# A change to a kernel

A Trainium2 kernel in raw Bass. Each change is traced through the code before it is run; then its result is given, and at the end why.

## The inputs

The reference program's inputs, by name, type and shape:

~~~text
x: float32 [6250, 128]
src: int32 [106250]
dst: int32 [106250]
edge_attr_20: float32 [106250, 20]
edge_weight: float32 [106250]
L0_gnn_phi_w1: float32 [3, 256, 256]
L0_gnn_phi_b1: float32 [3, 256]
L0_gnn_phi_w2: float32 [3, 256, 128]
L0_gnn_phi_b2: float32 [3, 128]
L0_gnn_psi_w1: float32 [3, 128, 256]
L0_gnn_psi_b1: float32 [3, 256]
L0_gnn_psi_w2: float32 [3, 256, 128]
L0_gnn_psi_b2: float32 [3, 128]
L0_gnn_proj_w: float32 [128, 128]
L0_gnn_proj_b: float32 [128]
L1_gnn_W_in2f: float32 [128, 128]
L1_gnn_W_f1: float32 [20, 128]
L1_gnn_b_f1: float32 [128]
L1_gnn_W_f2: float32 [128, 128]
L1_gnn_b_f2: float32 [128]
L1_gnn_W_o1: float32 [128, 128]
L1_gnn_b_o1: float32 [128]
L1_gnn_W_o2: float32 [128, 128]
L1_gnn_b_o2: float32 [128]
~~~

## The kernel

This version passes the check below. Parts that the changes do not touch are left out, as marked.

~~~python
import numpy as np
import concourse.bass as bass
from concourse import mybir
from contextlib import ExitStack
F32 = mybir.dt.float32
BF16 = mybir.dt.bfloat16
I32 = mybir.dt.int32
ALU = mybir.AluOpType
ACT = mybir.ActivationFunctionType
P = 128
NODES, EDGES, D, H, RBF, LAYERS = 6250, 106250, 128, 256, 20, 3
TILES = 4
GROUP = TILES * P
UNROLL = 4
GROUPS = -(-EDGES // (GROUP * UNROLL)) * UNROLL
AHEAD = 4
TABLE = (GROUPS + AHEAD) * TILES
WIN = 42
WIN3 = 3 * WIN
CHUNK = 512
CHUNKS = -(-NODES // CHUNK)
NPAD = CHUNK * CHUNKS
CT = CHUNK // P
NB = -(-NODES // P)
# ... lines 25 to 28 left out
SPARE = SORTED + NB
# ... lines 30 to 35 stand in the diff
    ctx = ExitStack()
    with ctx:
        def sb(name, shape, dt=F32):
            return ctx.enter_context(nc.sbuf_tensor(name, shape, dt))
        def ps(name, shape, dt=F32):
            return ctx.enter_context(nc.psum_tensor(name, shape, dt))
        def sem(name):
            return ctx.enter_context(nc.semaphore(name))
# ... lines 44 to 49 stand in the diff
        v1 = sb("v1", [P, LAYERS, H])
        v2 = sb("v2", [P, LAYERS, 2, D])
        b1_bc = sb("b1_bc", [P, LAYERS, H])
        b2_col = sb("b2_col", [P, LAYERS])
        c1_col = sb("c1_col", [P, LAYERS, 2])
        c2_col = sb("c2_col", [P, LAYERS])
        c2_bc = sb("c2_bc", [P, D])
        pw = sb("pw", [P, D])
        pb_col = sb("pb_col", [P, 1])
# ... lines 59 to 69 left out
        ones = sb("ones", [P, P])
# ... lines 71 to 74 left out
        iota1 = sb("iota1", [P, WIN])
# ... lines 76 to 81 stand in the diff
        idx = sb("idx", [P, UNROLL * TILES], I32)
        G = sb("G", [P, UNROLL, TILES * H])
        A3 = sb("A3", [WIN3, UNROLL, H], BF16)
        hot3 = sb("hot3", [P, 2, TILES, WIN3], BF16)
        hotT = sb("hotT", [WIN3, 2, GROUP], BF16)
        hot = sb("hot", [P, UNROLL, TILES, WIN])
        M = sb("M", [P, 2, TILES * H])
        agg = sb("agg", [P, 3, NPAD])
        inv = sb("inv", [P, NPAD])
        hT = sb("hT", [P, NPAD])
# ... lines 92 to 99 left out
        m_b = G[:, 0, 0:CHUNK]
        t_b = G[:, 0, CHUNK:2 * CHUNK]
        u_b = G[:, 1, :].rearrange("p (h n) -> p h n", h=2)
        r_b = G[:, 2, 0:CHUNK]
        xres = G[:, 2, CHUNK:2 * CHUNK]
        h_b = G[:, 3, 0:CHUNK]
        x_b = G[:, 3, CHUNK:2 * CHUNK]
        xres_t = xres.rearrange("p (t d) -> p t d", d=D)
        Bst = M[:, :, 0:2 * H].rearrange("p s (t f) -> p s t f", t=2)
        Af = M[:, 0, 2 * H:4 * H].rearrange("p (t f) -> p t f", t=2)
        Ar = M[:, 1, 2 * H:4 * H].rearrange("p (t f) -> p t f", t=2)
        A3st = sb("A3st", [P, 2, 2, 3, H], BF16)
# ... lines 112 to 117 stand in the diff
            at = taken[0]
            taken[0] += n
            assert taken[0] <= 2 * NPAD
            words = zone[:, at:at + n]
            return words if dt == F32 else words.bitcast(dt)
# ... lines 123 to 128 left out
        groups_i = part(NB, I32)
        zero_list_f = part(NB + TAIL)
        col_end = part(1)
        taken[0] = 0
        fbuf = part(UNROLL * GROUP)[0:RBF, :].rearrange("p (s e) -> p s e", s=UNROLL)
# ... lines 134 to 139 stand in the diff
        iota_t = part(SORTED)
        zero_rows = part(ROW)
        zero_list = part(NB + TAIL, I32)
        node_base = part(SORTED, I32)
# ... lines 144 to 146 left out
        PX = ps("PX", [P, 4, 512])
        PO = ps("PO", [P, 2, 512])
        PT = ps("PT", [P, 2, 512])
        PTb = [PT[:, s, :].bitcast(BF16) for s in range(2)]
        tab_bank = [PO, PT]
        s_w = sem("weights_in")
        s_tab = sem("edge_tables_in")
        s_pool0 = sem("pool_constants")
# ... lines 155 to 160 stand in the diff
        s_hot = sem("hot_built")
# ... lines 162 to 167 left out
        s_acc = sem("agg_added")
        s_zero = sem("agg_zeroed")
        s_z = sem("z_ready")
        s_t = sem("vector_step")
        s_m = sem("mean_ready")
# ... lines 173 to 178 stand in the diff
        s_at = sem("A_split_step")
# ... lines 180 to 182 left out
        s_xres = sem("x_rows_in")
        s_y = sem("y_ready")
# ... lines 185 to 189 left out
        s_keep = sem("features_kept")
# ... lines 191 to 221 left out
        s_xj = sem("rows_by_edge_copied")
# ... lines 223 to 232 left out
        s_norm = sem("rows_normed")
# ... lines 234 to 239 stand in the diff
            sp.dma_start(src_t[:, :], src).then_inc(s_tab, 16)
            sp.dma_start(G[:, 0, 0:TABLE].bitcast(I32), dst).then_inc(s_tab, 16)
            sp.dma_start(hT[:, :], xT).then_inc(s_tab, 16)
            loads = [
                (w1[:, :, 0:H], phi_w1[:, 0:P, :].rearrange("l p f -> p l f")),
# ... lines 245 to 276 left out
            def stored(eng, n):
                for half in range(2):
                    eng.wait_ge(s_store[half], (n + 1) * CHUNKS * 32)
            def load_window(l, g, u):
# ... lines 281 to 285 left out
                sp.dma_start(A3[:, u, 0:width], table[bass.ds(b * 3, WIN3), :]).then_inc(s_win[u], 16)
            with nc.allow_non_contiguous_dma(reason="rows of a table"):
# ... lines 288 to 290 left out
                for l in range(LAYERS):
                    stored(sp, l)
                    for u in range(UNROLL):
                        load_window(l, u, u)
# ... lines 295 to 308 stand in the diff
                                     "(t p c) f -> p t (c f)", p=P, c=3),
                                 H3st.rearrange("p t c f -> p t (c f)")).then_inc(s_xres, 16)
                sp.dma_start(rcut_t, rcut).then_inc(s_rcut, 16)
                sp.wait_ge(s_list, 1)
                with sp.Fori(0, NB + TAIL, 1) as n:
                    at = sp.value_load(zero_list[0:1, bass.ds(n, 1)], min_val=0, max_val=SPARE + NB - 1)
                    sp.dma_start(sorted_d[bass.ds(at * GROUP, GROUP), :].rearrange("(t p) w -> p t w", p=P),
                                 zero_rows.unsqueeze(1).to_broadcast([P, TILES, ROW])).then_inc(s_clear, 16)
                def load_f(i, u):
                    g = i * UNROLL + u
                    if not (isinstance(g, int) and g < UNROLL):
                        sp.wait_ge(s_Z, g - UNROLL + 1)
# ... lines 321 to 326 stand in the diff
                with sp.Fori(1, GROUPS // UNROLL, 1) as i:
# ... lines 328 to 353 left out
        def _(pool):
# ... lines 355 to 385 left out
            def rows_in_out(l, i):
                for u in range(UNROLL):
# ... lines 388 to 395 left out
                    for j in range(TILES):
                        at = bass.IndirectOffsetOnAxis(ap=idx[:, u * TILES + j:u * TILES + j + 1], axis=0)
                        if l < LAYERS:
                            pool.indirect_dma_start(
                                out=G[:, u, j * H:(j + 1) * H], out_offset=None, in_=B_d[l][:, :], in_offset=at,
                                bounds_check=last_row, oob_is_err=False).then_inc(s_G[u], 16)
                        else:
                            pool.indirect_dma_start(
                                out=sorted_d[:, :], out_offset=at, in_=rows[:, u, j, :], in_offset=None,
                                bounds_check=last_row, oob_is_err=False).then_inc(s_G[u], 16)
            with pool.Fori(0, CHUNKS, 1) as k:
                third_part(0, k)
            for l in range(LAYERS):
                for half in range(2):
                    pool.wait_ge(s_store[half], (l + 1) * CHUNKS * 32)
# ... lines 411 to 423 stand in the diff
                pool.wait_ge(s_z, (LAYERS - 1) * CHUNKS + k + 1)
                pool.tensor_copy(agg[:, 0, chunk(k)], zeros[:, 0:1].to_broadcast([P, CHUNK])).then_inc(s_zero, 1)
            pool.iota(iota_t, pattern=[[1, SORTED]], base=0, channel_multiplier=0,
                      allow_small_or_imprecise_dtypes=True).then_inc(s_zero, 1)
            pool.memset(zero_rows, 0.0).then_inc(s_zero, 1)
            with pool.Fori(0, CHUNKS, 1) as k:
                pool.wait_ge(s_hs, 3 * k + 3)
# ... lines 431 to 436 stand in the diff
                rows_in_out(LAYERS, i)
        @block.scalar
        def _(act):
# ... lines 440 to 442 left out
            def copy_B(n, k):
                for half in range(2):
                    q = (n * CHUNKS + k) * 2 + half
                    act.wait_ge(s_at, 3 * q + 1)
                    if not (isinstance(q, int) and q < 2):
                        act.wait_ge(s_store[half], (n * CHUNKS + k) * 32)
                    act.activation(Bst[:, half, :, :], tab_bank[half][:, :, H:2 * H], ACT.Copy).then_inc(s_bev, 1)
            def hotT_copy(c, s):
# ... lines 451 to 453 left out
                act.activation(hotT[:, s, :], PTb[s][0:WIN3, 0:GROUP], ACT.Copy).then_inc(s_hotT, 1)
            def edge_step(l, g, u):
                c = l * GROUPS + g
# ... lines 457 to 465 stand in the diff
                    edge_step(l, u, u)
# ... lines 467 to 479 stand in the diff
            with act.Fori(0, CHUNKS, 1) as k:
                act.wait_ge(s_x1p, k + 1)
                act.activation(m_b, PX[:, 0, :], ACT.Copy).then_inc(s_x1T, 1)
            def softplus_parts(c, s):
                act.wait_ge(s_Z, c + 1)
                act.activation(a_b, PX[:, s, :], ACT.Abs, bias=bf1_col[:, 0:1]).then_inc(s_abs, 1)
                act.wait_ge(s_abs, c + 1)
                act.activation(e_b, a_b, ACT.Exp, scale=-1.0).then_inc(s_exp, 1)
                act.wait_ge(s_exp, c + 1)
# ... lines 489 to 509 stand in the diff
                act.wait_ge(s_oa, 3 * k + 1)
                act.activation(t_b, m_b, ACT.Exp, scale=-1.0).then_inc(s_oa, 1)
                act.wait_ge(s_oa, 3 * k + 2)
                act.activation(xres, t_b, ACT.Ln, bias=1.0).then_inc(s_oa, 1)
# ... lines 514 to 516 left out
        def _(pe):
            pe.wait_ge(s_w, 16 * (N_W + 1))
            pe.wait_ge(s_pool0, 14)
# ... lines 520 to 527 stand in the diff
                        pe.wait_ge(s_bev, q - 1)
                        pe.wait_ge(s_am, q - 1)
                    for t in range(2):
                        mm = pe.matmul(tab_bank[half][:, t, :],
                                       h_b[:, (2 * half + t) * P:(2 * half + t + 1) * P],
                                       w1[:, n, :], start=True, stop=True)
                    mm.then_inc(s_tp, 1)
            def transposes(c, s):
# ... lines 536 to 538 left out
                for j in range(TILES):
                    mm = pe.transpose(PTb[s][0:WIN3, j * P:(j + 1) * P], hot3[:, s, j, :], ident_b[:, :])
                mm.then_inc(s_tr, 1)
            def sum_messages(l, c, s, u4):
# ... lines 543 to 545 left out
                for h in range(2):
                    for j in range(TILES):
                        mm = pe.matmul(PO[:, s, h * WIN:(h + 1) * WIN],
                                       M[:, s, j * H + h * P:j * H + (h + 1) * P], hot[:, u4, j, :],
                                       start=(j == 0), stop=(j == TILES - 1))
                if l == 0:
                    for j in range(TILES):
                        mm = pe.matmul(PO[:, s, 2 * WIN:3 * WIN], ones_b[:, :],
                                       hot[:, u4, j, :].bitcast(BF16)[:, 1::2],
                                       start=(j == 0), stop=(j == TILES - 1))
                mm.then_inc(s_seg, 1)
            def edge_step(l, i, u, first=False):
# ... lines 558 to 562 left out
                for j in range(TILES):
                    mm = pe.matmul(PX[:, 2 * (u % 2) + j // 2, (j % 2) * H:(j % 2 + 1) * H],
                                   hotT[:, u % 2, j * P:(j + 1) * P], A3[:, u, :], start=True, stop=True)
                mm.then_inc(s_X, 1)
# ... lines 567 to 573 stand in the diff
            pe.wait_ge(s_bev, 2 * CHUNKS)
            pe.wait_ge(s_am, 2 * CHUNKS)
            transposes(0, 0)
            for l in range(LAYERS):
                for u in range(UNROLL):
                    edge_step(l, 0, u, first=u == 0)
                with pe.Fori(1, GROUPS // UNROLL, 1) as i:
                    for u in range(UNROLL):
                        edge_step(l, i, u)
# ... lines 583 to 612 stand in the diff
            with pe.Fori(0, CHUNKS, 1) as k:
                pe.wait_ge(s_x1, k + 1)
                for t in range(CT):
                    mm = pe.transpose(PX[:, 0, t * P:(t + 1) * P], x_b[:, t * D:(t + 1) * D], ident[:, :])
                mm.then_inc(s_x1p, 1)
                pe.wait_ge(s_x1T, k + 1)
                for t in range(CT):
                    mm = pe.matmul(PX[:, 1, t * D:(t + 1) * D], m_b[:, t * P:(t + 1) * P], win2f[:, :],
                                   start=True, stop=True)
                mm.then_inc(s_hf, 1)
            def hidden(g, s, u4, step):
                pe.wait_ge(s_f[u4], (step + 1) * 16)
# ... lines 625 to 650 left out
            def filter_step(i, u):
                g = i * UNROLL + u
                c = LAYERS * GROUPS + g
                if u == UNROLL - 1:
                    hidden(g + 1, 0, 0, i + 1)
                else:
                    hidden(g + 1, (u + 1) % 2, u + 1, i)
                pe.wait_ge(s_hotT, c + 1)
                pe.wait_ge(s_win[u], (LAYERS * (GROUPS // UNROLL) + i + 1) * 16)
                if not (isinstance(g, int) and g < 2):
                    pe.wait_ge(s_xj, g - 1)
                    pe.wait_ge(s_prod, g - 1)
                for j in range(TILES):
                    mm = pe.matmul(PO[:, u % 2, j * D:(j + 1) * D], hotT[:, u % 2, j * P:(j + 1) * P],
                                   A3[:, u, 0:D], start=True, stop=True)
                mm.then_inc(s_X, 1)
                transposes(c + 1, (u + 1) % 2)
                pe.wait_ge(s_sp, g + 1)
                pe.matmul(PX[:, 2 + u % 2, :].rearrange("p (t d) -> p t d", d=D), ones_b[:, :],
                          bf2_3[:, :].unsqueeze(1).to_broadcast([P, TILES, D]),
                          start=True, stop=True, skip_group_check=True)
                for j in range(TILES):
                    mm = pe.matmul(PX[:, 2 + u % 2, j * D:(j + 1) * D], sp_b[:, u % 2, j * P:(j + 1) * P],
                                   wf2[:, :], start=False, stop=True, skip_group_check=True)
                mm.then_inc(s_Y, 1)
# ... lines 676 to 708 left out
        def _(dve):
# ... lines 710 to 722 left out
            dve.tensor_copy(idx[:, :], src_t[:, 0:UNROLL * TILES]).then_inc(s_idx, 2)
# ... lines 724 to 734 left out
            after_bf2(dve.scalar_tensor_tensor(out=bf2_3[:, :], in0=left, scalar=ident[:, 2:3], in1=chosen,
                                               op0=ALU.mult, op1=ALU.add))
            dve.wait_ge(s_bb, 1)
            bases = PX[:, 0, 0:GROUPS + AHEAD]
            dve.tensor_copy(base_i[:, :], bases[0:1, :]).then_inc(s_c, 1)
# ... lines 740 to 749 stand in the diff
                    q = tt * 2 + half
                    dve.wait_ge(s_tp, q + 1)
                    dve.tensor_tensor(out=Af, in0=tab_bank[half][:, :, 0:H],
                                      in1=b1_bc[:, n:n + 1, :].to_broadcast([P, 2, H]), op=ALU.add).then_inc(s_at, 1)
                    if not (isinstance(q, int) and q < 2):
                        dve.wait_ge(s_store[half], tt * 32)
                    dve.wait_ge(s_at, q * 3 + 1)
                    dve.tensor_copy(A3st[:, half, :, 0, :], Af).then_inc(s_at, 1)
                    dve.wait_ge(s_at, q * 3 + 2)
                    if not (isinstance(q, int) and q < 1):
                        dve.wait_ge(s_lo, q)
                    dve.tensor_tensor(out=Ar, in0=Af, in1=A3st[:, half, :, 0, :], op=ALU.subtract).then_inc(s_at, 1)
                    dve.wait_ge(s_at, q * 3 + 3)
                    dve.tensor_copy(A3st[:, half, :, 1, :], Ar).then_inc(s_am, 1)
            def build_hot(c, g, s, u4, sums=True):
# ... lines 765 to 768 left out
                for j in range(TILES):
# ... lines 770 to 772 left out
                    last = dve.tensor_scalar(hot3[:, s, j, :], iota3[:, :], col, None, ALU.is_equal)
# ... lines 774 to 802 left out
            def statistics(k, n):
                for t in range(CT):
                    last = dve.bn_stats(st4[:, t, :], y_b[:, t * D:(t + 1) * D])
                last.then_inc(s_bn, 1)
                dve.wait_ge(s_bn, 2 * n + 1)
                dve.tensor_copy(stats[:, bass.ds(k * CT, CT), :], st4[:, :, :])
                dve.tensor_copy(inv[:, chunk(k)], y_b).then_inc(s_bn, 1)
                dve.wait_ge(s_bn, 2 * n + 2)
            def inverse_std(n):
# ... lines 812 to 822 left out
                dve.tensor_tensor(out=veps[:, :], in0=veps[:, :], in1=std[:, :], op=ALU.add).then_inc(s_var, 1)
# ... lines 824 to 827 left out
                dve.tensor_tensor(out=rstd[:, :], in0=rstd[:, :], in1=veps[:, :], op=ALU.mult).then_inc(s_nt, 1)
                dve.wait_ge(s_nt, b + 6)
                dve.tensor_tensor(out=rstd[:, :], in0=rstd[:, :], in1=std[:, :], op=ALU.add).then_inc(s_nt, 1)
                dve.wait_ge(s_nt, b + 7)
                dve.tensor_scalar(rstd[:, :], rstd[:, :], 0.5, None, ALU.mult).then_inc(s_nt, 1)
# ... lines 833 to 835 left out
            def normalise(k, tiles):
                for t in range(tiles):
                    row = inv[:, bass.ds((k * CT + t) * D, D)]
# ... lines 839 to 849 stand in the diff
            for l in range(LAYERS):
# ... lines 851 to 855 left out
                with dve.Fori(1, GROUPS // UNROLL, 1) as i:
                    for u in range(UNROLL):
# ... lines 858 to 900 stand in the diff
                dve.wait_ge(s_nx, k + 1)
                dve.tensor_copy(x_b, inv[:, chunk(k)]).then_inc(s_x1, 1)
                hf = PX[:, 1, :].rearrange("p (t d) -> p t d", d=D)
                dve.wait_ge(s_hf, k + 1)
                dve.wait_ge(s_xres, (CHUNKS + k) * 16)
# ... lines 906 to 910 left out
            def shifted_softplus(c, s):
# ... lines 912 to 914 left out
                dve.tensor_scalar(q_b, PX[:, s, :], bf1_col[:, 0:1], 0.0, ALU.add, ALU.max).then_inc(s_q, 1)
# ... lines 916 to 1007 left out
            def filter_step(i, u):
                g = i * UNROLL + u
                c = LAYERS * GROUPS + g
                landed = (LAYERS * (GROUPS // UNROLL) + i) * TILES * 16
                if u % 2 == 0:
                    dve.wait_ge(s_G[u], landed)
                    dve.wait_ge(s_G[u + 1], landed)
                    dve.tensor_copy(idx[:, u * TILES:(u + 2) * TILES],
                                    place_i[:, bass.ds(g * TILES, 2 * TILES)]).then_inc(s_idx, 1)
                build_hot(c + 2, g + 2, u % 2, 0, sums=False)
                shifted_softplus(g + 1, (u + 1) % 2)
                dve.wait_ge(s_xj, g + 1)
                dve.wait_ge(s_Y, g + 1)
                for j in range(TILES):
                    t = bass.ds(g * TILES + j, 1)
                    dve.scalar_tensor_tensor(out=rows[:, u, j, 0:D], in0=xj_b[:, u % 2, j * D:(j + 1) * D],
                                             scalar=rcut_t[:, t], in1=PX[:, 2 + u % 2, j * D:(j + 1) * D],
                                             op0=ALU.mult, op1=ALU.mult)
# ... lines 1026 to 1031 stand in the diff
            with dve.Fori(1, GROUPS // UNROLL, 1) as i:
                for u in range(UNROLL):
                    filter_step(i, u)
            def sorted_step(i, u, first=False):
# ... lines 1036 to 1039 left out
                dve.tensor_tensor(out=hot128[:, u % 2, :, :],
                                  in0=iota_t[:, 0:P].unsqueeze(1).to_broadcast([P, TILES, P]),
                                  in1=rows[:, u, :, D:ROW].to_broadcast([P, TILES, P]),
                                  op=ALU.is_equal).then_inc(s_hot128, 1)
# ... lines 1044 to 1117 left out
~~~

## The check

Each version is built for the chip and then run in the instruction-level simulator with its race detector on. The run must end, and the outputs must be finite and agree with the reference within bounds. A version can fail by a data race, a semaphore race, a deadlock, NaN or inf, wrong values, a read of memory that it has not written, or a refusal by the build. The simulator fills memory that was never written with NaN and refuses most reads of bytes that still belong to an earlier tile.

## Change 1, to the kernel above

~~~diff
--- before.py
+++ after.py
@@ -30,6 +30,7 @@
 ROW = D + 1
 LOG2 = float(np.log(2.0))
 EPS = 1e-5
+EDGE_TILES = GROUPS * TILES
 FULL_TILES, REST = NODES // P, NODES % P
 def build(nc, xT, xN, src, dst, rcut, fT, phi_w1, phi_b1, phi_w2, phi_b2, psi_w1, psi_b1, psi_w2,
           psi_b2, psi_b2_last, proj_w, proj_b, w_in2f, w_f1, b_f1, w_f2, b_f2, w_o1, b_o1, w_o2, b_o2, out):
@@ -44,6 +45,7 @@
         B_d = [nc.dram_tensor(f"B_table{l}", [NPAD, H], F32, kind="Internal").ap() for l in range(LAYERS)]
         A3_d = [nc.dram_tensor(f"A_table{l}", [NPAD * 3, H], BF16, kind="Internal").ap() for l in range(LAYERS)]
         hf3_d = nc.dram_tensor("filter_table", [NPAD * 3, D], BF16, kind="Internal").ap()
+        hf_edge_d = nc.dram_tensor("filter_rows_by_edge", [EDGE_TILES * P, D], F32, kind="Internal").ap()
         sorted_d = nc.dram_tensor("sorted_messages", [(SPARE + NB) * GROUP, ROW], F32, kind="Internal").ap()
         w1 = sb("w1", [P, LAYERS, 2 * H])
         w2 = sb("w2", [P, LAYERS, 2, D])
@@ -76,6 +78,10 @@
         src_t = sb("src_t", [P, TABLE], I32)
         dst_f = sb("dst_f", [P, TABLE])
         base_i = sb("base_i", [1, GROUPS + AHEAD], I32)
+        outside = sb("outside", [P, 1])
+        outside_i = sb("outside_i", [P, 1], I32)
+        far_i = sb("far_i", [P, 3], I32)
+        far_f = sb("far_f", [P, 4])
         iota_b = sb("iota_b", [P, NB])
         below = sb("below", [P, P], BF16)
         not_below = sb("not_below", [P, P], BF16)
@@ -112,6 +118,13 @@
         H3st = A3st[:, 0, :, :, :].rearrange("p t c f -> p (t c f)").rearrange(
             "p (t c f) -> p t c f", t=CT, c=3)
         y_b = x_b
+        far_B = G[:, 0, 0:H]
+        far_A3 = G[:, 1, 0:3 * H // 2].bitcast(BF16).rearrange("p (c f) -> p c f", c=3)
+        far_hf3 = G[:, 1, 0:3 * D // 2].bitcast(BF16).rearrange("p (c f) -> p c f", c=3)
+        far_hot = G[:, 2, 0:CHUNK]
+        far_iota = G[:, 3, 0:CHUNK]
+        far_m = M[:, 0, 0:H]
+        far_hf = M[:, 0, 0:D]
         zone = agg[:, 1:3, :].rearrange("p a n -> p (a n)")
         taken = [0]
         def part(n, dt=F32):
@@ -134,6 +147,7 @@
         a_b, e_b, l_b, q_b = part(GROUP), part(GROUP), part(GROUP), part(GROUP)
         sp_b = part(2 * GROUP).rearrange("p (s e) -> p s e", s=2)
         xj_b = part(2 * GROUP).rearrange("p (s e) -> p s e", s=2)
+        xj_far = part(GROUP)
         rcut_t = part(TABLE)
         loc_f = part(GROUPS * TILES)
         place_i = part(GROUPS * TILES, I32)
@@ -155,6 +169,19 @@
         s_c = sem("vector_constants")
         s_bb = sem("bases_spread")
         s_bf2 = sem("bias_split_step")
+        s_os = sem("outside_step")
+        s_osum = sem("outside_summed")
+        s_far_dst = sem("far_dst_in")
+        s_far_idx = sem("far_indices")
+        s_far_rows = sem("far_rows_gathered")
+        s_far_step = sem("far_message_step")
+        s_far_hot = sem("far_hot_built")
+        s_far_seg = sem("far_summed")
+        s_far_acc = sem("far_added")
+        s_far_iota = sem("far_iota")
+        s_far_hf = sem("far_filter_rows")
+        s_far_out = sem("far_filter_rows_out")
+        s_far_xj = sem("far_rows_back")
         s_idx = sem("indices_staged")
         s_G = [sem(f"rows_gathered{i}") for i in range(UNROLL)]
         s_win = [sem(f"window_in{i}") for i in range(UNROLL)]
@@ -173,6 +200,8 @@
         s_u = sem("u_ready")
         s_ur = sem("u_relu")
         s_v = sem("v_ready")
+        s_x0 = sem("x_chunk_copied")
+        s_r = sem("psi_relu_ready")
         s_h = sem("h_ready")
         s_tp = sem("table_product")
         s_bev = sem("B_rows_copied")
@@ -234,6 +263,9 @@
         s_out = sem("rows_out")
         N_W = 24
         block = ctx.enter_context(nc.Block())
+        def any_outside(eng):
+            eng.wait_ge(s_os, 6)
+            return eng.value_load(outside_i[0:1, 0:1], min_val=0, max_val=P * TABLE) > 0
         chunk = lambda k: bass.ds(k * CHUNK, CHUNK)
         @block.sync
         def _(sp):
@@ -295,14 +327,22 @@
                     with sp.Fori(1, GROUPS // UNROLL, 1) as i:
                         for u in range(UNROLL):
                             load_window(l, i * UNROLL + u, u)
+                    with sp.If(any_outside(sp)):
+                        sp.wait_ge(s_acc, (l + 1) * GROUPS)
+                        with sp.Fori(1, EDGE_TILES + 1, 1) as t:
+                            sp.wait_ge(s_far_idx, l * EDGE_TILES + t)
+                            sp.dma_start(far_i[:, 0:1], dst[:, bass.ds(t - 1, 1)]).then_inc(s_far_dst, 16)
                     if l < LAYERS - 1:
                         with sp.Fori(0, CHUNKS, 1) as k:
                             store_tables(l + 1, k)
                 sp.wait_ge(s_acc, LAYERS * GROUPS)
-                with sp.Fori(0, CHUNKS, 1) as k:
-                    sp.wait_ge(s_m, (LAYERS - 1) * CHUNKS + k + 1)
+                def load_x_rows(k):
                     sp.dma_start(xres.rearrange("p (t d) -> p t d", d=D),
                                  xN[chunk(k), :].rearrange("(t p) d -> p t d", p=P)).then_inc(s_xres, 16)
+                load_x_rows(0)
+                with sp.Fori(1, CHUNKS, 1) as k:
+                    sp.wait_ge(s_y, k)
+                    load_x_rows(k)
                 with sp.Fori(0, CHUNKS, 1) as k:
                     sp.wait_ge(s_hlo, k + 1)
                     sp.dma_start(hf3_d[bass.ds(k * CHUNK * 3, CHUNK * 3), :].rearrange(
@@ -321,6 +361,12 @@
                     sp.dma_start(fbuf[:, u, :], fT[:, bass.ds(g * GROUP, GROUP)]).then_inc(s_f[u], 16)
                 sp.wait_ge(s_xres, 32 * CHUNKS)
                 sp.wait_ge(s_place, 1)
+                with sp.If(any_outside(sp)):
+                    with sp.Fori(1, EDGE_TILES + 1, 1) as t:
+                        sp.wait_ge(s_far_idx, LAYERS * EDGE_TILES + t)
+                        sp.dma_start(far_i[:, 0:1], dst[:, bass.ds(t - 1, 1)]).then_inc(s_far_dst, 16)
+                        sp.wait_ge(s_far_hf, t)
+                        sp.dma_start(hf_edge_d[bass.ds((t - 1) * P, P), :], far_hf).then_inc(s_far_out, 16)
                 for u in range(UNROLL):
                     load_f(0, u)
                     load_window(LAYERS, u, u)
@@ -411,13 +457,29 @@
                 rows_in_out(l, 0)
                 with pool.Fori(1, GROUPS // UNROLL, 1) as i:
                     rows_in_out(l, i)
+                with pool.If(any_outside(pool)):
+                    pool.wait_ge(s_acc, (l + 1) * GROUPS)
+                    pool.iota(far_iota, pattern=[[1, CHUNK]], base=0, channel_multiplier=0,
+                              allow_small_or_imprecise_dtypes=True).then_inc(s_far_iota, 1)
+                    with pool.Fori(0, EDGE_TILES, 1) as t:
+                        pool.wait_ge(s_far_idx, l * EDGE_TILES + t + 2)
+                        pool.reg_add(last_row, row_before, 1)
+                        pool.indirect_dma_start(
+                            out=far_B, out_offset=None, in_=B_d[l][:, :],
+                            in_offset=bass.IndirectOffsetOnAxis(ap=far_i[:, 2:3], axis=0),
+                            bounds_check=last_row, oob_is_err=False).then_inc(s_far_rows, 16)
+                        pool.indirect_dma_start(
+                            out=far_A3.rearrange("p c f -> p (c f)"), out_offset=None,
+                            in_=A3_d[l].rearrange("(n c) f -> n (c f)", c=3),
+                            in_offset=bass.IndirectOffsetOnAxis(ap=far_i[:, 1:2], axis=0),
+                            bounds_check=last_row, oob_is_err=False).then_inc(s_far_rows, 16)
                 if l < LAYERS - 1:
                     with pool.Fori(0, CHUNKS, 1) as k:
                         pool.wait_ge(s_z, l * CHUNKS + k + 1)
                         pool.tensor_copy(agg[:, 0, chunk(k)], zeros[:, 0:1].to_broadcast([P, CHUNK])).then_inc(s_zero, 1)
                         pool.tensor_copy(agg[:, 1, chunk(k)], zeros[:, 0:1].to_broadcast([P, CHUNK])).then_inc(s_zero, 1)
                         if l == 0:
-                            pool.wait_ge(s_h, CHUNKS + k + 1)
+                            pool.wait_ge(s_h, k + 1)
                             pool.tensor_copy(hT[:, chunk(k)], h_b).then_inc(s_keep, 1)
                         third_part(l + 1, k)
             with pool.Fori(0, CHUNKS, 1) as k:
@@ -431,6 +493,16 @@
                 pool.tensor_tensor(out=H3st[:, :, 2, :], in0=xres_t, in1=H3st[:, :, 1, :],
                                    op=ALU.subtract).then_inc(s_hlo, 1)
             pool.wait_ge(s_clear, 16 * (NB + TAIL))
+            with pool.If(any_outside(pool)):
+                pool.wait_ge(s_xres, 32 * CHUNKS)
+                with pool.Fori(0, EDGE_TILES, 1) as t:
+                    pool.wait_ge(s_far_idx, LAYERS * EDGE_TILES + t + 2)
+                    pool.reg_add(last_row, row_before, 1)
+                    pool.indirect_dma_start(
+                        out=far_hf3.rearrange("p c f -> p (c f)"), out_offset=None,
+                        in_=hf3_d.rearrange("(n c) f -> n (c f)", c=3),
+                        in_offset=bass.IndirectOffsetOnAxis(ap=far_i[:, 1:2], axis=0),
+                        bounds_check=last_row, oob_is_err=False).then_inc(s_far_rows, 16)
             pool.reg_mov(row_before, (SPARE + NB) * GROUP - 2)
             rows_in_out(LAYERS, 0)
             with pool.Fori(1, GROUPS // UNROLL, 1) as i:
@@ -457,9 +529,23 @@
                 hotT_copy(c + 1, (u + 1) % 2)
                 act.wait_ge(s_add, c + 1)
                 act.activation(M[:, u % 2, :], M[:, u % 2, :], ACT.Relu).then_inc(s_M, 1)
+            def node_step(l, k, first=False):
+                kk = l * CHUNKS + k
+                act.wait_ge(s_u, kk + 1)
+                act.activation(u_b[:, 0, :], PX[:, 1, :], ACT.Relu, bias=c1_col[:, l, 0:1]).then_inc(s_ur, 1)
+                act.activation(u_b[:, 1, :], PX[:, 2, :], ACT.Relu, bias=c1_col[:, l, 1:2]).then_inc(s_ur, 1)
+                if l < LAYERS - 1 and not first:
+                    copy_B(l + 1, k - 1)
+            act.wait_ge(s_tab, 48)
+            act.activation(h_b, hT[:, 0:CHUNK], ACT.Copy).then_inc(s_x0, 1)
+            act.wait_ge(s_tp, 2)
+            act.activation(h_b, hT[:, CHUNK:2 * CHUNK], ACT.Copy).then_inc(s_x0, 1)
             copy_B(0, 0)
-            with act.Fori(1, CHUNKS, 1) as k:
+            with act.Fori(1, CHUNKS - 1, 1) as k:
+                act.wait_ge(s_tp, 2 * k + 2)
+                act.activation(h_b, hT[:, bass.ds((k + 1) * CHUNK, CHUNK)], ACT.Copy).then_inc(s_x0, 1)
                 copy_B(0, k)
+            copy_B(0, CHUNKS - 1)
             hotT_copy(0, 0)
             for l in range(LAYERS):
                 for u in range(UNROLL):
@@ -467,13 +553,11 @@
                 with act.Fori(1, GROUPS // UNROLL, 1) as i:
                     for u in range(UNROLL):
                         edge_step(l, i * UNROLL + u, u)
-                with act.Fori(0, CHUNKS, 1) as k:
-                    kk = l * CHUNKS + k
-                    act.wait_ge(s_u, kk + 1)
-                    act.activation(u_b[:, 0, :], PX[:, 1, :], ACT.Relu, bias=c1_col[:, l, 0:1]).then_inc(s_ur, 1)
-                    act.activation(u_b[:, 1, :], PX[:, 2, :], ACT.Relu, bias=c1_col[:, l, 1:2]).then_inc(s_ur, 1)
-                    if l < LAYERS - 1:
-                        copy_B(l + 1, k)
+                node_step(l, 0, first=True)
+                with act.Fori(1, CHUNKS, 1) as k:
+                    node_step(l, k)
+                if l < LAYERS - 1:
+                    copy_B(l + 1, CHUNKS - 1)
             act.wait_ge(s_var, 1)
             act.activation(std[:, :], veps[:, :], ACT.Sqrt).then_inc(s_std, 1)
             act.preload_act_table_set("natural_log_exp_and_others")
@@ -489,21 +573,38 @@
                 if not (isinstance(c, int) and c < 1):
                     act.wait_ge(s_sp, c)
                 act.activation(l_b, e_b, ACT.Ln, bias=1.0).then_inc(s_ln, 1)
-            def filter_step(i, u):
+            def filter_step(i, u, far=False):
                 g = i * UNROLL + u
                 hotT_copy(LAYERS * GROUPS + g + 1, (u + 1) % 2)
                 act.wait_ge(s_X, LAYERS * GROUPS + g + 1)
                 if not (isinstance(g, int) and g < 2):
                     act.wait_ge(s_prod, g - 1)
-                act.activation(xj_b[:, u % 2, :], PO[:, u % 2, :], ACT.Copy).then_inc(s_xj, 1)
+                if far:
+                    if not (isinstance(g, int) and g < 1):
+                        act.wait_ge(s_xj, g)
+                    act.dma_start(xj_far.rearrange("p (t d) -> p t d", d=D),
+                                  hf_edge_d[bass.ds(g * GROUP, GROUP), :].rearrange(
+                                      "(t p) d -> p t d", p=P)).then_inc(s_far_xj, 16)
+                    act.wait_ge(s_far_xj, (g + 1) * 16)
+                    act.activation(xj_b[:, u % 2, :], xj_far, ACT.Copy).then_inc(s_xj, 1)
+                else:
+                    act.activation(xj_b[:, u % 2, :], PO[:, u % 2, :], ACT.Copy).then_inc(s_xj, 1)
                 softplus_parts(g + 1, (u + 1) % 2)
             act.wait_ge(s_place, 1)
             softplus_parts(0, 0)
-            for u in range(UNROLL):
-                filter_step(0, u)
-            with act.Fori(1, GROUPS // UNROLL, 1) as i:
+            with act.If(any_outside(act)):
+                act.wait_ge(s_far_out, 16 * EDGE_TILES)
                 for u in range(UNROLL):
-                    filter_step(i, u)
+                    filter_step(0, u, far=True)
+                with act.Fori(1, GROUPS // UNROLL, 1) as i:
+                    for u in range(UNROLL):
+                        filter_step(i, u, far=True)
+            with act.Else():
+                for u in range(UNROLL):
+                    filter_step(0, u)
+                with act.Fori(1, GROUPS // UNROLL, 1) as i:
+                    for u in range(UNROLL):
+                        filter_step(i, u)
             with act.Fori(0, CHUNKS, 1) as k:
                 act.wait_ge(s_o1, k + 1)
                 act.activation(m_b, PX[:, 0, :], ACT.Abs, bias=bo1_col[:, 0:1]).then_inc(s_oa, 1)
@@ -520,8 +621,13 @@
             pe.wait_ge(s_c, 3)
             last = pe.matmul(PX[:, 0, 0:GROUPS + AHEAD], first_row[:, :], dst_f[:, 0:TABLE:TILES],
                              start=True, stop=True).then_inc(s_bb, 1)
+            pe.wait_ge(s_os, 5)
+            pe.matmul(PX[:, 1, 0:1], ones[:, :], outside[:, :], start=True, stop=True).then_inc(s_osum, 1)
             def tables(n, k):
-                pe.wait_ge(s_h, n * CHUNKS + k + 1)
+                if n == 0:
+                    pe.wait_ge(s_x0, k + 1)
+                else:
+                    pe.wait_ge(s_h, (n - 1) * CHUNKS + k + 1)
                 for half in range(2):
                     q = (n * CHUNKS + k) * 2 + half
                     if not (isinstance(q, int) and q < 2):
@@ -567,7 +673,38 @@
                 transposes(c + 1, (u + 1) % 2)
                 if not first:
                     sum_messages(l, c - 1, (u - 1) % 2, (u - 1) % UNROLL)
+            def edge_sums(l, k):
+                for h in range(2):
+                    mm = pe.matmul(PX[:, 0, :], w2[:, l, h, :], agg[:, h, chunk(k)], start=h == 0, stop=h == 1)
+                mm.then_inc(s_z, 1)
+            def node_step(l, k, first=False, last=False):
+                kk = l * CHUNKS + k
+                pe.wait_ge(s_m, kk + 1)
+                if l == 0 and not first:
+                    pe.wait_ge(s_h, k)
+                for h in range(2):
+                    mm = pe.matmul(PX[:, 1 + h, :], v1[:, l, h * P:(h + 1) * P], m_b, start=True, stop=True)
+                mm.then_inc(s_u, 1)
+                if not last:
+                    edge_sums(l, k + 1)
+                if l < LAYERS - 1 and not first:
+                    tables(l + 1, k - 1)
+                pe.wait_ge(s_ur, 2 * kk + 2)
+                if l == 0:
+                    pe.matmul(PX[:, 1, :], pw[:, :], hT[:, chunk(k)], start=True, stop=True)
+                if l < LAYERS - 1:
+                    for h in range(2):
+                        mm = pe.matmul(PX[:, 3, :], v2[:, l, h, :], u_b[:, h, :], start=h == 0, stop=h == 1)
+                else:
+                    if not first:
+                        pe.wait_ge(s_y, k)
+                    for t in range(CT):
+                        for h in range(2):
+                            mm = pe.matmul(PX[:, 3, t * D:(t + 1) * D], u_b[:, h, t * P:(t + 1) * P],
+                                           v2[:, l, h, :], start=h == 0, stop=h == 1)
+                mm.then_inc(s_v, 1)
             pe.wait_ge(s_c, 6)
+            pe.wait_ge(s_os, 6)
             tables(0, 0)
             with pe.Fori(1, CHUNKS, 1) as k:
                 tables(0, k)
@@ -583,30 +720,28 @@
                 sum_messages(l, (l + 1) * GROUPS - 1, 1, UNROLL - 1)
                 pe.wait_ge(s_acc, (l + 1) * GROUPS)
                 pe.wait_ge(s_hotT, (l + 1) * GROUPS + 1)
-                with pe.Fori(0, CHUNKS, 1) as k:
-                    kk = l * CHUNKS + k
-                    for h in range(2):
-                        mm = pe.matmul(PX[:, 0, :], w2[:, l, h, :], agg[:, h, chunk(k)], start=h == 0, stop=h == 1)
-                    mm.then_inc(s_z, 1)
-                    pe.wait_ge(s_m, kk + 1)
-                    for h in range(2):
-                        mm = pe.matmul(PX[:, 1 + h, :], v1[:, l, h * P:(h + 1) * P], m_b, start=True, stop=True)
-                    mm.then_inc(s_u, 1)
-                    if l == 0:
-                        pe.matmul(PX[:, 0, :], pw[:, :], hT[:, chunk(k)], start=True, stop=True)
-                    pe.wait_ge(s_ur, 2 * kk + 2)
-                    if l < LAYERS - 1:
-                        for h in range(2):
-                            mm = pe.matmul(PX[:, 3, :], v2[:, l, h, :], u_b[:, h, :], start=h == 0, stop=h == 1)
-                        mm.then_inc(s_v, 1)
-                        tables(l + 1, k)
-                    else:
-                        for t in range(CT):
+                with pe.If(any_outside(pe)):
+                    sums = 3 if l == 0 else 2
+                    with pe.Fori(0, EDGE_TILES, 1) as t:
+                        with pe.Fori(0, CHUNKS, 1) as k:
+                            n = (l * EDGE_TILES + t) * CHUNKS + k
+                            pe.wait_ge(s_far_hot, n + 1)
                             for h in range(2):
-                                mm = pe.matmul(PX[:, 3, t * D:(t + 1) * D], u_b[:, h, t * P:(t + 1) * P],
-                                               v2[:, l, h, :], start=h == 0, stop=h == 1)
-                        mm.then_inc(s_v, 1)
-                        pe.wait_ge(s_y, k + 1)
+                                mm = pe.matmul(PX[:, h, :], far_m[:, h * P:(h + 1) * P], far_hot,
+                                               start=True, stop=True)
+                            if l == 0:
+                                mm = pe.matmul(PX[:, 2, :], ones[:, :], far_hot, start=True, stop=True)
+                            mm.then_inc(s_far_seg, 1)
+                    pe.wait_ge(s_far_acc, (l + 1) * EDGE_TILES * CHUNKS)
+                edge_sums(l, 0)
+                node_step(l, 0, first=True)
+                with pe.Fori(1, CHUNKS - 1, 1) as k:
+                    node_step(l, k)
+                node_step(l, CHUNKS - 1, last=True)
+                if l < LAYERS - 1:
+                    tables(l + 1, CHUNKS - 1)
+                else:
+                    pe.wait_ge(s_y, CHUNKS)
                 if l < LAYERS - 1:
                     pe.wait_ge(s_bev, 2 * CHUNKS * (l + 2))
                     pe.wait_ge(s_am, 2 * CHUNKS * (l + 2))
@@ -740,10 +875,89 @@
             dve.tensor_copy(G[:, 1, 0:GROUPS + AHEAD], bases).then_inc(s_c, 1)
             dve.wait_ge(s_c, 5)
             by_tile = dst_f[:, :].rearrange("p (g j) -> p g j", j=TILES)
+            real, out_f, below0 = G[:, 2, 0:TABLE], G[:, 3, 0:TABLE], G[:, 1, 0:TABLE]
+            dve.tensor_scalar(real, dst_f[:, :], 0.0, None, ALU.is_ge).then_inc(s_os, 1)
+            dve.wait_ge(s_os, 1)
             dve.tensor_tensor(out=by_tile, in0=by_tile,
                               in1=G[:, 1, 0:GROUPS + AHEAD].unsqueeze(2).to_broadcast([P, GROUPS + AHEAD, TILES]),
                               op=ALU.subtract).then_inc(s_c, 1)
             dve.wait_ge(s_c, 6)
+            dve.tensor_scalar(below0, dst_f[:, :], 0.0, None, ALU.is_lt).then_inc(s_os, 1)
+            dve.wait_ge(s_os, 2)
+            dve.scalar_tensor_tensor(out=out_f, in0=dst_f[:, :], scalar=float(WIN), in1=below0,
+                                     op0=ALU.is_ge, op1=ALU.add).then_inc(s_os, 1)
+            dve.wait_ge(s_os, 3)
+            dve.tensor_tensor(out=out_f, in0=out_f, in1=real, op=ALU.mult).then_inc(s_os, 1)
+            dve.wait_ge(s_os, 4)
+            dve.tensor_scalar(real, out_f, 1.0, 0.0, ALU.mult, ALU.add, accum_out=outside[:, :]).then_inc(s_os, 1)
+            dve.wait_ge(s_osum, 1)
+            dve.tensor_copy(outside_i[:, :], PX[:, 1, 0:1]).then_inc(s_os, 1)
+            dve.tensor_copy(far_f[:, 0:1], outside[:, :]).then_inc(s_far_idx, 1)
+            def far_indices(n, t, by_source=True):
+                dve.wait_ge(s_far_dst, 16 * (n + 1))
+                if by_source:
+                    dve.tensor_copy(far_i[:, 2:3], src_t[:, bass.ds(t, 1)])
+                dve.tensor_scalar(far_i[:, 1:2], far_i[:, 0:1], 0, None, ALU.max)
+            def far_edges(l):
+                with dve.If(any_outside(dve)):
+                    dve.wait_ge(s_acc, (l + 1) * GROUPS)
+                    dve.wait_ge(s_far_iota, l + 1)
+                    with dve.Fori(0, EDGE_TILES, 1) as t:
+                        n = l * EDGE_TILES + t
+                        step = 5 * n
+                        far_indices(n, t)
+                        dve.tensor_copy(far_f[:, 0:1], far_i[:, 0:1])
+                        dve.tensor_scalar(far_f[:, 1:2], dst_f[:, bass.ds(t, 1)], 0.0, None,
+                                          ALU.is_lt).then_inc(s_far_step, 1)
+                        dve.wait_ge(s_far_step, step + 1)
+                        dve.scalar_tensor_tensor(out=far_f[:, 2:3], in0=dst_f[:, bass.ds(t, 1)],
+                                                 scalar=float(WIN), in1=far_f[:, 1:2],
+                                                 op0=ALU.is_ge, op1=ALU.add).then_inc(s_far_step, 1)
+                        dve.wait_ge(s_far_step, step + 2)
+                        dve.scalar_tensor_tensor(out=far_f[:, 3:4], in0=far_f[:, 0:1], scalar=1.0,
+                                                 in1=far_f[:, 2:3], op0=ALU.add,
+                                                 op1=ALU.mult).then_inc(s_far_idx, 1)
+                        dve.wait_ge(s_far_idx, n + 2)
+                        dve.tensor_scalar(far_f[:, 3:4], far_f[:, 3:4], -1.0, None, ALU.add)
+                        dve.wait_ge(s_far_rows, 32 * (n + 1))
+                        dve.tensor_tensor(out=far_m, in0=far_A3[:, 0, :], in1=far_A3[:, 1, :],
+                                          op=ALU.add).then_inc(s_far_step, 1)
+                        dve.wait_ge(s_far_step, step + 3)
+                        dve.tensor_tensor(out=far_m, in0=far_m, in1=far_A3[:, 2, :],
+                                          op=ALU.add).then_inc(s_far_step, 1)
+                        dve.wait_ge(s_far_step, step + 4)
+                        dve.tensor_tensor(out=far_m, in0=far_m, in1=far_B, op=ALU.add).then_inc(s_far_step, 1)
+                        dve.wait_ge(s_far_step, step + 5)
+                        dve.tensor_scalar(far_m, far_m, 0.0, None, ALU.max)
+                        with dve.Fori(0, CHUNKS, 1) as k:
+                            m = n * CHUNKS + k
+                            dve.tensor_scalar(far_hot, far_iota, far_f[:, 3:4], None,
+                                              ALU.is_equal).then_inc(s_far_hot, 1)
+                            dve.wait_ge(s_far_hot, m + 1)
+                            dve.tensor_scalar(far_f[:, 3:4], far_f[:, 3:4], -float(CHUNK), None, ALU.add)
+                            dve.wait_ge(s_far_seg, m + 1)
+                            for h in range(3 if l == 0 else 2):
+                                part_sum = agg[:, h, bass.ds(k * CHUNK, CHUNK)]
+                                last = dve.tensor_tensor(out=part_sum, in0=part_sum, in1=PX[:, h, :], op=ALU.add)
+                            last.then_inc(s_far_acc, 1)
+                            dve.wait_ge(s_far_acc, m + 1)
+            def far_filter_rows():
+                def tile(t):
+                    far_indices(LAYERS * EDGE_TILES + t, t, by_source=False)
+                    dve.tensor_copy(far_f[:, 0:1], far_i[:, 0:1]).then_inc(s_far_idx, 1)
+                    dve.wait_ge(s_far_rows, 32 * LAYERS * EDGE_TILES + 16 * (t + 1))
+                    if not (isinstance(t, int) and t < 1):
+                        dve.wait_ge(s_far_out, 16 * t)
+                    dve.tensor_tensor(out=far_hf, in0=far_hf3[:, 0, :], in1=far_hf3[:, 1, :],
+                                      op=ALU.add).then_inc(s_far_step, 1)
+                    dve.wait_ge(s_far_step, 5 * LAYERS * EDGE_TILES + t + 1)
+                    dve.tensor_tensor(out=far_hf, in0=far_hf, in1=far_hf3[:, 2, :],
+                                      op=ALU.add).then_inc(s_far_hf, 1)
+                    dve.wait_ge(s_far_hf, t + 1)
+                with dve.If(any_outside(dve)):
+                    tile(0)
+                    with dve.Fori(1, EDGE_TILES, 1) as t:
+                        tile(t)
             def split_A(n, k):
                 for half in range(2):
                     tt = n * CHUNKS + k
@@ -839,11 +1053,44 @@
                     last = dve.tensor_scalar(row, row, mean[:, bass.ds(k * CT + t, 1)],
                                              rstd[:, bass.ds(k * CT + t, 1)], ALU.subtract, ALU.mult)
                 return last
-            dve.tensor_copy(h_b, hT[:, 0:CHUNK]).then_inc(s_h, 1)
+            def means(l, k):
+                kk = l * CHUNKS + k
+                dve.wait_ge(s_z, kk + 1)
+                dve.scalar_tensor_tensor(out=t_b, in0=agg[:, 2, chunk(k)], scalar=b2_col[:, l:l + 1],
+                                         in1=PX[:, 0, :], op0=ALU.mult, op1=ALU.add).then_inc(s_t, 1)
+                dve.wait_ge(s_t, 2 + kk + 1)
+                dve.tensor_tensor(out=m_b, in0=t_b, in1=inv[:, chunk(k)], op=ALU.mult).then_inc(s_m, 1)
+            def node_step(l, k, first=False, last=False):
+                kk = l * CHUNKS + k
+                if not last:
+                    means(l, k + 1)
+                if l < LAYERS - 1:
+                    if not first:
+                        split_A(l + 1, k - 1)
+                    dve.wait_ge(s_v, kk + 1)
+                    dve.tensor_scalar(r_b, PX[:, 3, :], c2_col[:, l:l + 1], 0.0, ALU.add, ALU.max).then_inc(s_r, 1)
+                    dve.wait_ge(s_r, kk + 1)
+                    if l == 0:
+                        if not first:
+                            dve.wait_ge(s_keep, k)
+                        dve.scalar_tensor_tensor(out=h_b, in0=PX[:, 1, :], scalar=pb_col[:, 0:1],
+                                                 in1=r_b, op0=ALU.add, op1=ALU.add).then_inc(s_h, 1)
+                    else:
+                        dve.wait_ge(s_keep, CHUNKS)
+                        dve.tensor_tensor(out=h_b, in0=hT[:, chunk(k)], in1=r_b, op=ALU.add).then_inc(s_h, 1)
+                else:
+                    dve.wait_ge(s_v, kk + 1)
+                    dve.wait_ge(s_xres, 16 * (k + 1))
+                    by_node = lambda b: b.rearrange("p (t d) -> p t d", d=D)
+                    dve.tensor_tensor(out=by_node(r_b), in0=by_node(PX[:, 3, :]),
+                                      in1=c2_bc[:, :].unsqueeze(1).to_broadcast([P, CT, D]),
+                                      op=ALU.add).then_inc(s_r, 1)
+                    dve.wait_ge(s_r, kk + 1)
+                    dve.tensor_tensor(out=y_b, in0=r_b, in1=xres, op=ALU.add).then_inc(s_y, 1)
+                    dve.wait_ge(s_y, k + 1)
+                    statistics(k, k)
             split_A(0, 0)
             with dve.Fori(1, CHUNKS, 1) as k:
-                dve.wait_ge(s_tp, 2 * k)
-                dve.tensor_copy(h_b, hT[:, chunk(k)]).then_inc(s_h, 1)
                 split_A(0, k)
             build_hot(0, 0, 0, 0)
             build_hot(1, 1, 1, 1)
@@ -858,43 +1105,20 @@
                         edge_step(l, i, u)
                 for n in (2, 1):
                     accumulate(l, (l + 1) * GROUPS - n, GROUPS - n, n % 2)
+                far_edges(l)
                 if l == 0:
                     dve.wait_ge(s_acc, GROUPS)
                     dve.tensor_scalar(inv[:, :], agg[:, 2, :], 1.0, None, ALU.max).then_inc(s_t, 1)
                     dve.wait_ge(s_t, 1)
                     dve.reciprocal(inv[:, :], inv[:, :]).then_inc(s_t, 1)
                     dve.wait_ge(s_t, 2)
-                with dve.Fori(0, CHUNKS, 1) as k:
-                    kk = l * CHUNKS + k
-                    st = 2 + 2 * kk
-                    dve.wait_ge(s_z, kk + 1)
-                    dve.scalar_tensor_tensor(out=t_b, in0=agg[:, 2, chunk(k)], scalar=b2_col[:, l:l + 1],
-                                             in1=PX[:, 0, :], op0=ALU.mult, op1=ALU.add).then_inc(s_t, 1)
-                    dve.wait_ge(s_t, st + 1)
-                    dve.tensor_tensor(out=m_b, in0=t_b, in1=inv[:, chunk(k)], op=ALU.mult).then_inc(s_m, 1)
-                    dve.wait_ge(s_v, kk + 1)
-                    if l < LAYERS - 1:
-                        dve.tensor_scalar(r_b, PX[:, 3, :], c2_col[:, l:l + 1], 0.0, ALU.add, ALU.max).then_inc(s_t, 1)
-                        dve.wait_ge(s_t, st + 2)
-                        if l == 0:
-                            dve.scalar_tensor_tensor(out=h_b, in0=PX[:, 0, :], scalar=pb_col[:, 0:1],
-                                                     in1=r_b, op0=ALU.add, op1=ALU.add).then_inc(s_h, 1)
-                        else:
-                            dve.wait_ge(s_keep, CHUNKS)
-                            dve.tensor_tensor(out=h_b, in0=hT[:, chunk(k)], in1=r_b,
-                                              op=ALU.add).then_inc(s_h, 1)
-                        split_A(l + 1, k)
-                    else:
-                        dve.wait_ge(s_xres, 16 * (k + 1))
-                        yb = r_b.rearrange("p (t d) -> p t d", d=D)
-                        dve.tensor_tensor(out=yb, in0=PX[:, 3, :].rearrange("p (t d) -> p t d", d=D),
-                                          in1=c2_bc[:, :].unsqueeze(1).to_broadcast([P, CT, D]),
-                                          op=ALU.add).then_inc(s_t, 1)
-                        dve.wait_ge(s_t, st + 2)
-                        dve.tensor_tensor(out=y_b.rearrange("p (t d) -> p t d", d=D), in0=yb, in1=xres.rearrange("p (t d) -> p t d", d=D),
-                                          op=ALU.add).then_inc(s_y, 1)
-                        dve.wait_ge(s_y, k + 1)
-                        statistics(k, k)
+                means(l, 0)
+                node_step(l, 0, first=True)
+                with dve.Fori(1, CHUNKS - 1, 1) as k:
+                    node_step(l, k)
+                node_step(l, CHUNKS - 1, last=True)
+                if l < LAYERS - 1:
+                    split_A(l + 1, CHUNKS - 1)
             inverse_std(0)
             with dve.Fori(0, CHUNKS, 1) as k:
                 normalise(k, CT).then_inc(s_nx, 1)
@@ -1026,6 +1250,7 @@
                 dve.tensor_copy(rows[:, u, :, D], loc_f[:, bass.ds(g * TILES, TILES)]).then_inc(s_prod, 1)
             dve.wait_ge(s_rcut, 16)
             dve.wait_ge(s_place, 1)
+            far_filter_rows()
             shifted_softplus(0, 0)
             for u in range(UNROLL):
                 filter_step(0, u)
~~~

### Trace

1. The hunks in order.
 - Constants: `EDGE_TILES` = 208·4 = 832.
 - DRAM: `hf_edge_d`. SBUF: `outside`, `outside_i`, `far_i`, `far_f`.
 - Views: `far_B`, `far_A3`, `far_hf3`, `far_hot`, `far_iota` on `G`; `far_m`, `far_hf` on `M`. Zone part `xj_far`, 512 words.
 - Semaphores: `s_os`, `s_osum`, the `s_far_*` set, `s_x0`, `s_r`.
 - `any_outside`: a wait on `s_os` and a register load from `outside_i`.
 - sp: far `dst` loads per layer and before the filter; `load_x_rows` now waits on `s_y`, not `s_m`.
 - pool: far gathers, `far_iota`; the `s_h` wait loses its CHUNKS offset.
 - act: the first-table copies of `hT` into `h_b` move here from DVE; `node_step`; a far branch in `filter_step`.
 - pe: a sum of `outside` into PX bank 1; `tables` waits on `s_x0` for n = 0; pipelined `edge_sums`/`node_step`; far sums into PX banks 0 to 2.
 - dve: the outside count, using `real`, `below0`, `out_f` on `G`; `far_edges`, `far_filter_rows`, `means`, `node_step`; the old `h_b` copies are removed.

2. Sizes. GROUPS = 208, TABLE = 212·4 = 848, CHUNKS = 13, NPAD = 6656. The new SBUF tensors hold a few words per partition, so growth is small. The visible zone parts through `place_i` are 2048 + 2048 + 1024 + 1024 + 512 + 848 + 832 + 832 = 9168 words against 13312. Some parts are left out, so the total cannot be formed.

3. The node pipeline: can `m_b` be overwritten early? For k = 0, DVE runs `means(l, 0)`, then `means(l, 1)` waits for `s_z` at kk+2. PE issues `edge_sums(l, k + 1)` after the two matmuls that read `m_b`, and the Trainium skill's TensorE page has matmuls start and complete in program order. That closes `m_b`. PX bank 0 is rewritten only after `pe.wait_ge(s_m, kk + 1)`, which follows the read in `means`.

4. PX bank 1 in layer 0 now holds the `pw` product. It is written after `pe.wait_ge(s_ur, 2 * kk + 2)`, when both Relu reads are over. DVE reads it after `s_v`. The next trip's v1 matmul waits `pe.wait_ge(s_h, k)`. For k = 1 that is `s_h` ≥ 1, the increment of the reading instruction.

5. `h_b` between layers. Chunk k is written by DVE after `split_A(l + 1, k - 1)`, which waits for both `s_tp` values of chunk k-1, and in layer 0 after `dve.wait_ge(s_keep, k)`. PE's table product of chunk k-1 is therefore done. At k = 12 the last table follows outside the loop on PE, ACT and DVE alike. `tables` for n = 1 waits `(n - 1) * CHUNKS + k + 1`, matching a count that no longer includes 13 initial copies; the pool wait `s_h >= k + 1` matches too.

6. Can the pipelined order deadlock? At k = 1 PE does v1, `edge_sums(2)`, `tables(l+1, 0)`, then waits on `s_ur`. ACT does both Relus, then `copy_B(l+1, 0)`. DVE does `means(2)`, `split_A(l+1, 0)`, then waits on `s_v`. Each wait is on something issued earlier by its producer; no cycle appears.

7. `xres`: load 0 follows `s_acc` at 3·208, load k follows `s_y` ≥ k, and the `y_b` add that reads `xres` makes that increment. One load is in flight at a time, so `s_xres` at 16(k+1) is exact.

8. Far counters. DVE's copy `far_f[:, 0:1]` gives `s_far_idx` = 1 at the start. sp's t = 1 waits for 1, DVE's tile 0 brings it to 2, pool's t = 0 waits for 2. Tile 831 ends at 833, and layer 1's first sp wait is 832 + 1. The gathers are waited for at 32(n+1) before the next `far_indices` rewrites columns 1 and 2. `far_hot` is rewritten only after `s_far_seg`. These agree. Whether the check's edges take the branch is not shown.

9. The startup now. DVE's scratch is `real, out_f, below0 = G[:, 2, 0:TABLE], G[:, 3, 0:TABLE], G[:, 1, 0:TABLE]`. `below0` lands on the bases copy in `G[:, 1, 0:212]`, but only after `dve.wait_ge(s_c, 6)`, set by the subtraction that reads it. `real` lies in `G[:, 2]`, which nothing else visible touches this early. `out_f` covers `G[:, 3]`, words 0 to 847.

10. `h_b = G[:, 3, 0:CHUNK]`, words 0 to 511 of the same row. So `h_b` lies wholly within `out_f`. Formerly DVE itself wrote `h_b`, in its own queue after the startup. Now ACT does: `act.wait_ge(s_tab, 48)`, then `act.activation(h_b, hT[:, 0:CHUNK], ACT.Copy).then_inc(s_x0, 1)`. Is that write ordered against `out_f`?

11. The wait `s_tab` ≥ 48 is met by three loads: `src_t`, the raw `dst` in `G[:, 0]`, and `hT`. It says nothing of DVE's work. DVE writes `out_f` at `s_os` 3, rewrites it at 4 and reads it at 5, without a wait on ACT's copy. PE's `pe.wait_ge(s_os, 6)` before `tables(0, 0)` holds the reader of `h_b`, not its writer.

12. Could left-out lines order the pair? Lines 440 to 442 in ACT are unchanged from the earlier version, so they cannot name `s_os`. An old semaphore that DVE raises after `out_f` would come from `split_A(0, 0)` or later, which waits on `s_tp`, hence on `s_x0`, hence on this very copy; waiting on it would hang. In the other direction, DVE would need a wait that implies `s_x0` ≥ 1 before `s_os` 3. `s_x0` is new, its only printed waiter is PE's `tables`, and that runs after `s_os` 6. Neither direction is ordered.

13. The likely timing is harmful as well. DVE's chain needs `s_bb`, from a PE matmul behind `pe.wait_ge(s_w, 16 * (N_W + 1))`, all the weights. ACT needs only the three table loads, so chunk 0 of `hT` can land first and then be replaced by the 0/1 marks of `out_f`; `tables(0, 0)` would multiply those marks. The Trainium skill's overview states that the engines run independently and that unsynchronised access to the same memory is a hazard.

14. The second copy, of chunk 1, follows `act.wait_ge(s_tp, 2)`; PE reaches that only after `s_os` 6, so it is ordered, as are later trips through `s_tp` ≥ 2k + 2. Only the first copy is loose, but it runs on every input, inside no `If`.

15. Weighing. The pipelined node loops and their counts hold on the printed lines. The fault found is met at startup: ACT's write of `h_b` and DVE's writes and reads of `out_f` share `G[:, 3, 0:512]` with no semaphore between them. Wrong table rows for chunk 0 would be the consequence, but the race detector meets the unordered pair first. The forecast is a data race.

Verdict before the run: it fails with a data race (chance of passing: 5 in 100).

### Result

The version failed with a data race.

~~~text
RaceCondition: Single-core race (core 0)
WRITE(G) without proper synchronization with prior op WRITE(G) which is Activation instruction #1, but this WRITE is only synchronized with Activation instructions through #0.
Prior Instruction I-1827 : ACT Activation wait:S[edge_tables_in]>=48 out=[dt.float32@G_set+3072:[[4096, 128], [1, 512]]] in=[dt.float32@hT_set:[[6656, 128], [1, 512]], 0, 1, 0] func=ActivationFunctionType.Copy  update:S[x_chunk_copied]++1
Current Instruction I-4068 : DVE TensorScalarPtr wait:S[outside_step]>=2 out=[dt.float32@G_set+3072:[[4096, 128], [1, 848]]] in=[dt.float32@dst_f_set:[[848, 128], [1, 848]], 42, dt.float32@G_set+1024:[[4096, 128], [1, 848]]] op0=AluOpType.is_ge reverse0=False op1=AluOpType.add reverse1=False apply_transpose=False is_tensor_scalar_addr=False is_scalar_tensor_tensor=True is_tensor_tensor_scan=False negate_second_output=False  update:S[outside_step]++1
~~~

## Trying a fix

Steps 10 to 13 found this fault. Prior write I-1827 is ACT's first `h_b` copy, waiting only for `edge_tables_in` 48; current write I-4068 is DVE's first `out_f` write, after `outside_step` 2. Both begin at `G_set+3072`. ACT must wait until `out_f` is finished.

~~~diff
--- before.py
+++ after.py
@@ -538,4 +538,5 @@
                     copy_B(l + 1, k - 1)
             act.wait_ge(s_tab, 48)
+            act.wait_ge(s_os, 6)
             act.activation(h_b, hT[:, 0:CHUNK], ACT.Copy).then_inc(s_x0, 1)
             act.wait_ge(s_tp, 2)
~~~

The last reader of `out_f` raises `s_os` to 5, and the sixth increment follows it, so the copy now comes after every scratch access. Six is the final count, already awaited by PE and `any_outside`. DVE's printed chain to six needs PE but no ACT result, so no cycle appears. The remaining risk is a fault hidden behind this startup race, in the pipelined node loops, the far branch or left-out lines. Chance of passing: 80 in 100.

The patched version passed the check.

The run confirms the patched order in the simulator; it was not run on a chip. The patch cures the fault: `act.wait_ge(s_os, 6)` holds the writer of `h_b` itself. A count of 5 would do for `out_f`, since the sixth increment only follows the copy into `outside_i`. The wait is one cure and not the only one: scratch for `out_f` on bytes that `h_b` does not share would remove the conflict as well. Given up is the overlap of ACT's first copy with DVE's startup count. Whether the far branch ran is not shown.

## Why change 1 failed

A semaphore wait orders only work that came before the increments it counts. The table loads counted by `s_tab` say nothing of DVE's scratch, and PE's wait before `tables(0, 0)` holds the reader of `h_b`, not its writer. In the earlier kernel DVE made that copy itself and `out_f` did not exist.

The Trainium skill's overview page makes unsynchronised access a real hazard between independent engines. On a chip (not run), `tables(0, 0)` could multiply 0/1 marks, or ACT could spoil `out_f` before it is summed. The rule comes from the code and that page.

The trace in hindsight. The forecast before the first run was right. Steps 10 and 11 decided it, and both hold. Recounted, 208 groups, 848 table columns, 13 chunks and the 9168 visible zone words hold as well.

Step 12 rested partly on left-out ACT lines; the message settles the direction that the detector tested. Step 13's harmful order, ACT first, is the order in which the message lists the two writes, while the values that would follow were not run. That step's claim that ACT needs only the three table loads is not shown, because lines 440 to 442 are left out and may hold earlier waits; the race does not rest on it. Step 2 left the zone total open because parts are not printed. The pass of the patched version bears out the node pipeline of steps 3 to 7; it does not show whether the far counters of step 8 were exercised.

To carry over. When a write to a shared view moves to another engine, or a new alias of its bytes is added, list every alias, startup scratch included, and for each conflicting pair on two engines find a wait, or a chain of waits, that orders one access after the other; a wait that holds only the view's reader does not order its writer.
